# A change to a kernel

A Trainium2 kernel in raw Bass. Each change is traced through the code before it is run; then its result is given, and at the end why.

## The inputs

From the reference program:

~~~python
kernel_name = 'mk_conv_attn_hybrid_d2_conv_nchw1024_r4_29b6e8'
~~~

The reference program's inputs, by name, type and shape:

~~~text
x: float32 [16, 256, 14, 14]
L0_conv_w1: float32 [64, 256, 1, 1]
L0_conv_b1: float32 [64]
L0_conv_g1: float32 [64]
L0_conv_be1: float32 [64]
L0_conv_w2: float32 [64, 64, 3, 3]
L0_conv_b2: float32 [64]
L0_conv_g2: float32 [64]
L0_conv_be2: float32 [64]
L0_conv_w3: float32 [256, 64, 1, 1]
L0_conv_b3: float32 [256]
L0_conv_g3: float32 [256]
L0_conv_be3: float32 [256]
L0_conv_residual_scale: float32 [1]
L1_attn_w_qkv: float32 [256, 768]
L1_attn_w_out: float32 [256, 256]
L1_attn_b_out: float32 [256]
L1_ffn_gate_w: float32 [256, 8]
L1_ffn_gate_b: float32 [8]
L1_ffn_w1: float32 [8, 256, 1024]
L1_ffn_b1: float32 [8, 1024]
L1_ffn_w2: float32 [8, 1024, 256]
L1_ffn_b2: float32 [8, 256]
~~~

## The kernel

This version passes the check below. Parts that the changes do not touch are left out, as marked.

~~~python
from contextlib import ExitStack
import concourse.bass as bass
from concourse import mybir
F32 = mybir.dt.float32
I32 = mybir.dt.int32
FR = mybir.dt.float32r
U32 = mybir.dt.uint32
ALU = mybir.AluOpType
ACT = mybir.ActivationFunctionType
X = mybir.AxisListType.X
B, C, HW, SIDE = 16, 256, 196, 14
TOKENS = B * HW
MID = 64
HALF = HW // 2
TILES = B * 2
CHUNKS = 8
CW = 2 * HW
HEADS, DH = 16, 16
E, FF = 8, 1024
BN_EPS = LN_EPS = 1e-5
COLS = -(-TOKENS // 128)
NONE = E * COLS
ROW = C + E
SLOTS = (2 * TOKENS - E) // 128 + E
W1HI, W1LO, W2HI, W2LO = 0, 2 * FF, 4 * FF, 6 * FF
WSET = 8 * FF
BSET = FF + C
UNITS = 2 * E
UW = 2 * FF
EARLY = 4
LAG = {"in": 0, "norm": 1, "qkv": 2, "soft": 3, "ctx": 4, "out": 5, "norm2": 6}
STEPS = {
    "in": {"vec": ["mix0", "mix1"], "act": ["relu0", "relu1", "keep"], "pe": ["turn"]},
    "norm": {"vec": ["stat0", "stat1", "agg0", "agg1"], "act": ["norm0", "norm1", "xT"], "pe": ["xT"], "pool": ["bias"]},
    "qkv": {"pe": ["v", "q", "k"]},
    "soft": {"vec": ["kmax", "kneg", "qmax", "qsub", "qsum", "qrec", "krec"],
             "act": ["v", "kexp0", "kexp1", "qexp", "kT"], "pe": ["kT"], "pool": ["q"]},
    "ctx": {"vec": ["ctx0", "ctx1"], "act": ["proj"], "pe": ["ctx", "proj"]},
    "out": {"vec": ["add"], "pe": ["out"]},
    "norm2": {"vec": ["stat0", "stat1", "agg0", "agg1"], "act": ["norm0", "norm1", "xT"], "pe": ["xT", "logits"]},
    "root": {"vec": ["eps", "seed", "guess"] + [f"newton{k}{m}" for k in range(3) for m in range(3)] + ["shift"]},
    "route": {"vec": ["bias", "max", "sub", "sum", "rec", "prob", "top0", "top1", "top2", "top3",
                      "at0", "at1", "at2", "at3", "den", "atf", "denr", "one1", "one2", "both", "run0", "comb",
                      "run1", "scale", "run2", "run3", "pos", "pos1", "pos2", "slot1", "slot2", "slots",
                      "column", "row", "places"],
              "act": ["exp"], "pe": ["rank"]},
}
ROUTE_LAG = 8
SLOTS_A = B + 9
HOT_LAG = 11
POOL_HALVES = 14
RING = 6
def after(stage, engine, name, i):
    steps = STEPS[stage][engine]
    return i * len(steps) + steps.index(name) + 1
def moe_block(nc, x, w1t, w2t, w3t, norms, res_scale, wqkv, wout, bout, gate_w, gate_b, ew1, ew2, eb, out):
    split_w = nc.dram_tensor("split_weights", [E, 128, 2, 2 * UW], F32, kind="Internal").ap()
    norm_rows = nc.dram_tensor("normalised_rows", [TOKENS + 128, ROW], F32, kind="Internal").ap()
    ctx = ExitStack()
    with ctx:
        def sb(name, shape, dt=F32):
            return ctx.enter_context(nc.sbuf_tensor(name, shape, dt))
        def sem(name):
            return ctx.enter_context(nc.semaphore(name))
        img = sb("img", [128, B, 4 * HW])
        vecs = sb("vecs", [128, 3, 3, 2])
        bst = sb("bst", [128, 2, CHUNKS, 6])
        bmv = sb("bmv", [128, 2, 2])
        bn = sb("bn", [128, 8, 2])
        rs = sb("rs", [128, 6])
        coef = sb("coef", [128, 3, 2, 2])
        wq = sb("wq", [128, 2, 3 * C])
        wo = sb("wo", [128, 2, C])
        bo2 = sb("bo2", [HALF, 2, C])
        gw = sb("gw", [128, 2, E])
        gb = sb("gb", [HALF, 4, E])
        ident = sb("ident", [128, 128])
        ones = sb("ones", [HALF, 128])
        upper = sb("upper", [HALF, HALF])
        heads = sb("heads", [128, 128])
        iotf = sb("iotf", [128, NONE])
        expert_id = sb("expert_id", [HALF, 4, E])
        expert_row = sb("expert_row", [HALF, 4, E])
        tokid_i = sb("tokid_i", [HALF, TILES], I32)
        tokid = sb("tokid", [HALF, TILES])
        xT = sb("xT", [128, 2, 2, HW])
        stt = sb("stt", [HALF, 2, 2, 2, 6])
        mv = sb("mv", [HALF, 2, 2, 2, 2])
        sm = sb("sm", [HALF, 2, 4, 2, 2])
        qr = sb("qr", [HALF, 2, 3, 2 * HEADS])
        kx = sb("kx", [128, 2, 4, 2])
        lg = sb("lg", [HALF, 2, 4, E])
        rt = sb("rt", [HALF, 12, 4, E])
# ... lines 94 to 126 left out
        with ExitStack() as scope:
            def mem(name, shape, dt=F32):
                return scope.enter_context(nc.sbuf_tensor(name, shape, dt))
# ... lines 130 to 139 left out
            padrow = scope.enter_context(nc.sbuf_tensor("padrow", [128, ROW], F32))
        with ExitStack() as scope:
            def mem(name, shape):
                return scope.enter_context(nc.sbuf_tensor(name, shape, F32))
# ... lines 144 to 162 left out
        ps = ctx.enter_context(nc.psum_tensor("ps", [128, 8, 512], F32))
# ... lines 164 to 179 left out
        S = {st: {en: sem(f"{st}_steps_of_{en}") for en in STEPS[st]} for st in STEPS}
# ... lines 181 to 215 left out
        def wait_for(eng, stage, engine, name, i):
            if i >= 0:
                eng.wait_ge(S[stage][engine], after(stage, engine, name, i))
        def hot_rows(eng, q, between=None):
            g, k = q // 2, q % 2
            wait_for(eng, "route", "vec", "places", g)
            if q:
                eng.wait_ge(s_tmm, q)
            for t in range(4):
                eng.tensor_scalar(hot_row[:, t, :], iotf[0:HALF, 0:128], place[:, g % 2, 1, k, t:t + 1], None,
                                  ALU.is_equal).then_inc(s_hrow, 1)
                if between:
                    between()
        def hot_cols(eng, q, between=None):
            g, k = q // 2, q % 2
            wait_for(eng, "route", "vec", "places", g)
            if q:
                eng.wait_ge(s_tmm, q)
            for t in range(4):
                eng.tensor_scalar(hot_col[:, t, :], iotf[0:HALF, :], place[:, g % 2, 0, k, t:t + 1],
                                  tokid[:, 4 * g + t:4 * g + t + 1], ALU.is_equal, ALU.mult).then_inc(s_hcol, 1)
                if between:
                    between()
        @block.sync
        def _(sp):
# ... lines 241 to 255 left out
            def load_matrix(u):
                if u >= 2:
                    sp.wait_ge(s_lo, u - 1)
                src = ew1[u // 2] if u % 2 == 0 else ew2[u // 2]
                sp.dma_start(raw[u % 2].rearrange("p (k f) -> p k f", k=2 if u % 2 == 0 else 8),
                             src.rearrange("(k p) f -> p k f", p=128)).then_inc(s_raw[u % 2], 16)
            def store_parts(u):
                sp.wait_ge(s_hi, u + 1)
                sp.wait_ge(s_lo, u + 1)
                sp.dma_start(split_w[u // 2, :, u % 2, :],
                             wset[:, (u % 2) * 3 * UW + UW:(u % 2 + 1) * 3 * UW].bitcast(F32)).then_inc(s_split[u % 2], 16)
# ... lines 267 to 275 left out
            def load_part(e, n):
                p, w = e % 2, WSET // WPARTS
                if n or e:
                    sp.wait_ge(s_w, LOAD_E * e + 16 * n)
                if n < WPARTS:
                    sp.dma_start(wset[:, p * WSET + n * w:p * WSET + (n + 1) * w].bitcast(F32),
                                 split_w[e].rearrange("p m n -> p (m n)")[:, n * w:(n + 1) * w]).then_inc(s_w, 16)
                else:
                    sp.dma_start(bset[:, p * BSET:(p + 1) * BSET],
                                 eb[e:e + 1, :].to_broadcast([128, BSET])).then_inc(s_w, 16)
            def load_expert(e):
                for n in range(WPARTS + 1):
                    load_part(e, n)
            sp.wait_ge(s_const, NCONST)
            sp.dma_start(norm_rows[TOKENS:TOKENS + 128, :], padrow[:, :]).then_inc(s_padw, 16)
            sp.dma_start(out[TOKENS:TOKENS + 128, :], padrow[:, 0:C]).then_inc(s_padw, 16)
            def split_step(u):
                store_parts(u)
                if u + 2 < UNITS:
                    load_matrix(u + 2)
            for u in range(EARLY):
                split_step(u)
            for n in range(SLOTS_A):
                if n + EARLY < UNITS:
                    split_step(n + EARLY)
                i = n - LAG["out"]
                if 0 <= i < B:
# ... lines 303 to 305 left out
                if n > ROUTE_LAG and n % 2:
# ... lines 307 to 310 left out
                    sp.dma_start(norm_rows[2 * g * HW:(2 * g + 2) * HW, :].rearrange("(j p) d -> p j d", p=HALF),
                                 rows[:, at:at + 2, :, :].rearrange("p i j d -> p (i j) d")
                                 ).then_inc(s_rows[g % (RING // 2)], 16)
                if n == UNITS - EARLY:
                    for a in range(2):
                        sp.wait_ge(s_split[a], 16 * UNITS // 2)
                if UNITS - EARLY <= n <= UNITS - EARLY + WPARTS:
                    load_part(0, n - UNITS + EARLY)
            load_expert(1)
            sp.wait_ge(s_tab, TAB_STEPS)
# ... lines 321 to 325 left out
        def _(pool):
            count = [0]
            def built(ins):
                ins.then_inc(s_const, 1)
                count[0] += 1
                pool.wait_ge(s_const, count[0])
# ... lines 332 to 359 left out
            def split_rest(u):
                a = u % 2
                pool.wait_ge(s_hi, u + 1)
                pool.tensor_tensor(part_lo[a], raw[a], part_hi[a].bitcast(F32), ALU.subtract).then_inc(s_lo, 1)
            pool.wait_ge(s_wh, 2)
            pool.tensor_tensor(w2l[:, :, :, :], w2s[:, :, :].unsqueeze(2).to_broadcast([128, 9, 2, MID]),
                               w2h[:, :, :, :].bitcast(F32), ALU.subtract).then_inc(s_wl, 1)
            pool.tensor_tensor(w3l[:, :], w3s[:, :], w3h[:, :].bitcast(F32), ALU.subtract).then_inc(s_wl, 1)
            for u in range(2):
                split_rest(u)
            pool.wait_ge(s_lo, 2)
            for c in range(CHUNKS):
                pool.wait_ge(s_ph, CHUNKS + c + 1)
                pool.wait_ge(s_ca, CHUNKS + c + 1)
                at = mid2[MID:128, c * CW:(c + 1) * CW]
                pool.tensor_tensor(at, relu[MID:128, c % 2, :], at.bitcast(F32), ALU.subtract).then_inc(s_pl, 1)
            pool.wait_ge(s_pl, 2 * CHUNKS)
            for u in range(2, EARLY):
                split_rest(u)
            def norm_bias(i):
                wait_for(pool, "norm", "act", "norm1", i)
                t = img[0:HALF, i, 0:2 * C]
                pool.tensor_tensor(t, t, bo2[:, :, :].rearrange("p j d -> p (j d)"), ALU.add).then_inc(S["norm"]["pool"], 1)
            def soft_q(i):
                p = i % 2
                wait_for(pool, "soft", "vec", "qrec", i)
                wait_for(pool, "ctx", "pe", "ctx", i - 2)
                pool.tensor_tensor(qn[:, p, :].rearrange("p (g d) -> p g d", d=DH),
                                   qe[:, p, :].rearrange("p (g d) -> p g d", d=DH),
                                   qr[:, p, 2, :].unsqueeze(2).to_broadcast([HALF, 2 * HEADS, DH]),
                                   ALU.mult).then_inc(S["soft"]["pool"], 1)
            pool.wait_ge(s_wa, 9 * 16)
            for n in range(SLOTS_A):
                if 0 <= n - HOT_LAG < POOL_HALVES:
                    hot_cols(pool, n - HOT_LAG)
                if 0 <= n - LAG["norm"] < B:
                    norm_bias(n - LAG["norm"])
                if 0 <= n - LAG["soft"] < B:
                    soft_q(n - LAG["soft"])
                if n + EARLY < UNITS:
                    split_rest(n + EARLY)
            pool.wait_ge(s_res, 16 * B)
            for a in range(RING // 2):
                pool.wait_ge(s_rows[a], 16 * len(range(a, B // 2, RING // 2)))
            pool.wait_ge(s_padw, 32)
            def gather(i, r):
                pool.wait_ge(s_ids, i + 1)
                if not isinstance(i, int) or i >= 2:
                    pool.wait_ge(s_meta, i - 1)
                    pool.wait_ge(s_eT, i - 1)
                    pool.sem_inc(s_go, 1)
                pool.indirect_dma_start(xr[:, r % 2, :], None, norm_rows,
                                        bass.IndirectOffsetOnAxis(ids[:, r % 4, :], 0)).then_inc(s_xr[r % 2], 16)
            def add_rows(i, r):
                pool.wait_ge(s_y, i + 1)
                pool.wait_ge(s_kept, i + 1)
                if not isinstance(i, int) or i >= 1:
                    pool.wait_ge(s_add, i * 16)
                pool.sem_inc(s_go, 1)
                pool.indirect_dma_start(out, bass.IndirectOffsetOnAxis(ids_add[:, r % 2, :], 0), ys[:, r % 2, :], None,
                                        compute_op=ALU.add).then_inc(s_add, 16)
            def pool_slot(m, r):
                if not isinstance(m, int) or m + 1 < SLOTS:
                    gather(m + 1, r + 1)
                if not isinstance(m, int) or 0 <= m - 2 < SLOTS:
                    add_rows(m - 2, r + 2)
            gather(0, 0)
            for m in range(4):
                pool_slot(m, m)
            with pool.Fori(1, SLOTS // 4 - 1) as g:
                for r in range(4):
                    pool_slot(4 * g + r, r)
            for m in range(SLOTS - 4, SLOTS + 2):
                pool_slot(m, m % 4)
            pool.wait_ge(s_add, 16 * SLOTS)
        @block.scalar
        def _(act):
            def split_leading(u):
                a = u % 2
                act.wait_ge(s_raw[a], 16 * (u // 2 + 1))
                if u >= 2:
                    act.wait_ge(s_split[a], 16 * (u // 2))
                act.copy(part_hi[a], raw[a]).then_inc(s_hi, 1)
            act.wait_ge(s_wc, 16 * NCW)
            act.copy(w2h[:, :, :, :], w2s[:, :, :].unsqueeze(2).to_broadcast([128, 9, 2, MID])).then_inc(s_wh, 1)
            act.copy(w3h[:, :], w3s[:, :]).then_inc(s_wh, 1)
            for u in range(2):
                split_leading(u)
            def apply(layer, c):
                n = layer * CHUNKS + c
                if n >= 2:
                    act.wait_ge(s_pl, n - 1)
                act.activation(relu[:, c % 2, :], ps_chunk(c), ACT.Relu, bias=coef[:, layer, 1, 0:1],
                               scale=coef[:, layer, 0, 0:1]).then_inc(s_ca, 1)
            act.wait_ge(s_fin, 1)
            for c in range(CHUNKS):
                apply(0, c)
            act.wait_ge(s_sp, 1)
            act.activation(rs[:, 2:3], rs[:, 1:2], ACT.Exp, scale=-1.0).then_inc(s_sp, 1)
            act.wait_ge(s_sp, 3)
            act.activation(rs[:, 4:5], rs[:, 3:4], ACT.Ln).then_inc(s_sp, 1)
            for u in range(2, 4):
                split_leading(u)
            act.wait_ge(s_fin, 2)
            for c in range(CHUNKS):
                apply(1, c)
            for c in range(CHUNKS):
                for h in range(2):
                    act.wait_ge(s_conv, 2 * CHUNKS + 2 * c + h + 1)
                    act.copy(img[:, 2 * c:2 * c + 2, (2 + h) * HW:(3 + h) * HW],
                             ps_chunk((2 * c + h) % 8).rearrange("p (b n) -> p b n", b=2)).then_inc(s_ca, 1)
            def in_relu(i):
                p = i % 2
                for k in range(2):
                    wait_for(act, "in", "vec", f"mix{k}", i)
                    act.activation(tc[:, p, k, :], tc[:, p, k, :], ACT.Relu,
                                   bias=coef[:, 2, 1, k:k + 1]).then_inc(S["in"]["act"], 1)
            def in_keep(i):
                wait_for(act, "in", "pe", "turn", i)
                act.copy(img[0:HALF, i, 0:2 * C], psT[0:HALF, :]).then_inc(S["in"]["act"], 1)
            def normalise(stage, which, i, n, out):
                act.wait_ge(S["root"]["vec"], n * len(STEPS["root"]["vec"]))
                for j in range(2):
                    act.activation(out[j], img[0:HALF, i, j * C:(j + 1) * C], ACT.Identity,
                                   scale=sm[:, n % 2, 1, which, j:j + 1],
                                   bias=sm[:, n % 2, 3, which, j:j + 1]).then_inc(S[stage]["act"], 1)
            def norm_norm(i, n):
                wait_for(act, "norm", "pe", "xT", i - 2)
                normalise("norm", 0, i, n, [xh[:, i % 2, j, :] for j in range(2)])
            def norm2_norm(i, n):
                if i >= RING:
                    g = (i - RING) // 2
                    act.wait_ge(s_rows[g % (RING // 2)], 16 * (g // (RING // 2) + 1))
                normalise("norm2", 1, i, n, [rows[:, i % RING, j, 0:C] for j in range(2)])
            def norm_xT(i):
                wait_for(act, "norm", "pe", "xT", i)
                wait_for(act, "qkv", "pe", "k", i - 2)
                act.copy(xT[:, i % 2, :, :].rearrange("p k n -> p (k n)"), psX[:, 0:CW]).then_inc(S["norm"]["act"], 1)
            def soft_v(i):
                wait_for(act, "qkv", "pe", "v", i)
                wait_for(act, "out", "pe", "out", i - 3)
                act.copy(vT[:, i % 3, :, :].rearrange("p k n -> p (k n)"), psV[:, 0:CW]).then_inc(S["soft"]["act"], 1)
            def soft_exps(i):
                p = i % 2
                wait_for(act, "soft", "vec", "kneg", i)
                wait_for(act, "soft", "pe", "kT", i - 2)
                for h in range(2):
                    act.activation(ek[:, p, h, :], psK[:, h * HW:(h + 1) * HW], ACT.Exp, bias=kx[:, p, 1, h:h + 1],
                                   accum_out=kx[:, p, 2, h:h + 1]).then_inc(S["soft"]["act"], 1)
                wait_for(act, "soft", "vec", "qsub", i)
                act.activation(qe[:, p, :], qe[:, p, :], ACT.Exp, scale=float(DH) ** -0.5).then_inc(S["soft"]["act"], 1)
            def soft_kT(i):
                p = i % 2
                wait_for(act, "soft", "pe", "kT", i)
                wait_for(act, "ctx", "pe", "ctx", i - 2)
                act.copy(ekt[:, p, :, :].rearrange("p j d -> p (j d)"), psE[0:HALF, :]).then_inc(S["soft"]["act"], 1)
            def ctx_proj(i):
                wait_for(act, "ctx", "pe", "proj", i)
                wait_for(act, "out", "pe", "out", i - 2)
                act.copy(pr[:, i % 2, :, :].rearrange("p k d -> p (k d)"), psE[:, :]).then_inc(S["ctx"]["act"], 1)
            def norm2_xT(i):
                wait_for(act, "norm2", "pe", "xT", i)
                wait_for(act, "norm2", "pe", "logits", i - 2)
                act.copy(xT2[:, i % 2, :, :].rearrange("p k n -> p (k n)"), psL[:, 0:CW]).then_inc(S["norm2"]["act"], 1)
            def route_exp(g):
                wait_for(act, "route", "vec", "sub", g)
                act.activation(rt[:, 0], rt[:, 0], ACT.Exp).then_inc(S["route"]["act"], 1)
            for n in range(SLOTS_A):
                for stage, do in (("soft", soft_v), ("soft", soft_exps), ("in", in_relu),
                                  ("soft", soft_kT), ("norm2", lambda i: norm2_norm(i, n)),
                                  ("norm", lambda i: norm_norm(i, n)), ("in", in_keep), ("ctx", ctx_proj)):
                    if 0 <= n - LAG[stage] < B:
                        do(n - LAG[stage])
                if n >= ROUTE_LAG and n % 2 == 0 and (n - ROUTE_LAG) // 2 < B // 2:
                    route_exp((n - ROUTE_LAG) // 2)
                if n + EARLY < UNITS:
                    split_leading(n + EARLY)
                for stage, do in (("norm", norm_xT), ("norm2", norm2_xT)):
                    if 0 <= n - LAG[stage] < B:
                        do(n - LAG[stage])
            act.activation(rs[:, 2:3], rs[:, 1:2], ACT.Gelu)
            act.wait_ge(s_tab, TAB_STEPS)
            def pick_ids(i, r):
                column = act.value_load(tbi[0:1, 1, bass.ds(i, 1)], min_val=0, max_val=NONE)
                act.copy(ids[:, r % 4, :], table_ids[:, bass.ds(column, 1)]).then_inc(s_ids, 1)
            def keep_ids(i, r):
                act.wait_ge(s_ids, i + 1)
                if not isinstance(i, int) or i >= 2:
                    act.wait_ge(s_add, 16 * i - 16)
                act.copy(ids_add[:, r % 2, :], ids[:, r % 4, :]).then_inc(s_kept, 1)
            def turned(i, p):
                act.wait_ge(s_eT, i + 1)
                act.copy(xrTh[:, p, :], ps[:, 0, 0:C]).then_inc(s_xhi, 1)
            def gelu(i, p):
                for h in range(2):
                    act.wait_ge(s_hb, 2 * i + h + 1)
                    act.activation(hb[:, p, h * 512:(h + 1) * 512], hb[:, p, h * 512:(h + 1) * 512],
                                   ACT.Gelu).then_inc(s_ge, 1)
            def turned_hidden(i, p):
                for h in range(2):
                    act.wait_ge(s_hT, 2 * i + h + 1)
                    act.copy(hTh[:, p, h * 512:(h + 1) * 512], ps[:, 3 + h, :]).then_inc(s_hhi, 1)
            def act_slot(m, r):
                st = isinstance(m, int)
                p = r % 2
                if not st or 0 <= m - 2 < SLOTS:
                    turned_hidden(m - 2, p)
                if not st or m < SLOTS:
                    turned(m, p)
                if not st or m + 2 < SLOTS:
                    if not st or m >= 2:
                        act.wait_ge(s_kept, m - 1)
                    pick_ids(m + 2, r + 2)
                if not st or 0 <= m - 1 < SLOTS:
                    gelu(m - 1, 1 - p)
                    keep_ids(m - 1, r + 3)
            pick_ids(0, 0)
            pick_ids(1, 1)
            for m in range(4):
                act_slot(m, m)
            with act.Fori(1, SLOTS // 4 - 1) as g:
                for r in range(4):
                    act_slot(4 * g + r, r)
            for m in range(SLOTS - 4, SLOTS + 2):
                act_slot(m, m % 4)
        @block.tensor
        def _(pe):
            pe.wait_ge(s_w1, 32)
            for c in range(CHUNKS):
                if c % 2 == 0:
                    pe.wait_ge(s_x[c // 2], 32)
                for k in range(2):
                    last = pe.matmul(ps_chunk(c), w1s[:, k, :], img[:, 2 * c:2 * c + 2, k * HW:(k + 1) * HW],
                                     start=(k == 0), stop=(k == 1))
                last.then_inc(s_conv, 1)
            pv = pad[:, :].rearrange("p (b r c) -> p b r c", b=B, c=16)
            pe.wait_ge(s_wl, 2)
            for c in range(CHUNKS):
                pe.wait_ge(s_pl, c + 1)
                for t in range(9):
                    r, d = t // 3, t % 3
                    for n, w in enumerate((w2h, w2l)):
                        last = pe.matmul(ps_chunk(c), w[:, t, :, :].rearrange("p a o -> p (a o)"),
                                         pv[:, 2 * c:2 * c + 2, r:r + SIDE, d:d + SIDE],
                                         start=(t == 0 and n == 0), stop=(t == 8 and n == 1))
                last.then_inc(s_conv, 1)
            for c in range(CHUNKS):
                for h in range(2):
                    n = 2 * c + h
                    pe.wait_ge(s_ca, CHUNKS + n + 1 if n < 8 else 2 * CHUNKS + n - 7)
                    pe.wait_ge(s_pl, CHUNKS + c + 1)
                    for k, w in enumerate((w3h, w3l)):
                        last = pe.matmul(ps_chunk(n % 8), w[:, h * 128:(h + 1) * 128], mid2[:, c * CW:(c + 1) * CW],
                                         start=(k == 0), stop=(k == 1))
                    last.then_inc(s_conv, 1)
            pe.wait_ge(s_wa, 9 * 16)
            pe.wait_ge(s_const, NCONST)
            pe.wait_ge(s_ca, 4 * CHUNKS)
            def in_turn(i):
                p = i % 2
                wait_for(pe, "in", "act", "relu1", i)
                wait_for(pe, "in", "act", "keep", i - 1)
                if i > HOT_LAG:
                    pe.wait_ge(s_tadd, i - HOT_LAG)
                for j in range(2):
                    for k in range(2):
                        last = pe.transpose(psT[0:HALF, j * C + k * 128:j * C + (k + 1) * 128],
                                            tc[:, p, k, j * HALF:(j + 1) * HALF], ident[:, :])
                last.then_inc(S["in"]["pe"], 1)
            def norm_xT(i):
                p = i % 2
                wait_for(pe, "norm", "act", "norm1", i)
                wait_for(pe, "norm", "act", "xT", i - 1)
                for k in range(2):
                    for j in range(2):
                        last = pe.transpose(psX[:, k * HW + j * HALF:k * HW + (j + 1) * HALF],
                                            xh[:, p, j, k * 128:(k + 1) * 128], ident[0:HALF, 0:HALF])
                last.then_inc(S["norm"]["pe"], 1)
            def qkv_q(i):
                p = i % 2
                wait_for(pe, "norm", "act", "xT", i)
                wait_for(pe, "soft", "vec", "qsub", i - 1)
                for j in range(2):
                    for k in range(2):
                        last = pe.matmul(psQ[0:HALF, j * C:(j + 1) * C], xT[:, p, k, j * HALF:(j + 1) * HALF],
                                         wq[:, k, 0:C], start=(k == 0), stop=(k == 1))
                last.then_inc(S["qkv"]["pe"], 1)
            def qkv_kv(i, dst, off, free):
                p = i % 2
                wait_for(pe, "norm", "act", "xT", i)
                wait_for(pe, "soft", "act", free, i - 1)
                for h in range(2):
                    for k in range(2):
                        last = pe.matmul(dst[:, h * HW:(h + 1) * HW], wq[:, k, off + h * 128:off + (h + 1) * 128],
                                         xT[:, p, k, :], start=(k == 0), stop=(k == 1))
                last.then_inc(S["qkv"]["pe"], 1)
            def soft_kT(i):
                p = i % 2
                wait_for(pe, "soft", "act", "kexp1", i)
                wait_for(pe, "ctx", "act", "proj", i - 2)
                for j in range(2):
                    for h in range(2):
                        last = pe.transpose(psE[0:HALF, j * C + h * 128:j * C + (h + 1) * 128],
                                            ek[:, p, h, j * HALF:(j + 1) * HALF], ident[:, :])
                last.then_inc(S["soft"]["pe"], 1)
            def ctx_ctx(i):
                p = i % 2
                wait_for(pe, "soft", "act", "kT", i)
                wait_for(pe, "soft", "pool", "q", i)
                wait_for(pe, "out", "vec", "add", i - 1)
                for h in range(2):
                    for j in range(2):
                        last = pe.matmul(psC[:, h * 128:(h + 1) * 128], ekt[:, p, j, h * 128:(h + 1) * 128],
                                         qn[:, p, j * C + h * 128:j * C + (h + 1) * 128], start=(j == 0), stop=(j == 1))
                last.then_inc(S["ctx"]["pe"], 1)
            def ctx_proj(i):
                p = i % 2
                wait_for(pe, "ctx", "vec", "ctx1", i)
                wait_for(pe, "soft", "act", "kT", min(i + 1, B - 1))
                for h in range(2):
                    last = pe.matmul(psE[:, h * C:(h + 1) * C], cT[:, p, h, :], wo[:, h, :], start=True, stop=True)
                last.then_inc(S["ctx"]["pe"], 1)
            def out_out(i):
                wait_for(pe, "ctx", "act", "proj", i)
                for j in range(2):
                    for h in range(2):
                        last = pe.matmul(psC[0:HALF, j * C:(j + 1) * C], vT[:, i % 3, h, j * HALF:(j + 1) * HALF],
                                         pr[:, i % 2, h, :], start=(h == 0), stop=(h == 1))
                last.then_inc(S["out"]["pe"], 1)
            def norm2_xT(i):
                wait_for(pe, "norm2", "act", "norm1", i)
                wait_for(pe, "norm2", "act", "xT", i - 1)
                if i % 2 == 0:
                    wait_for(pe, "route", "vec", "bias", i // 2 - 1)
                for k in range(2):
                    for j in range(2):
                        last = pe.transpose(psL[:, k * HW + j * HALF:k * HW + (j + 1) * HALF],
                                            rows[:, i % RING, j, k * 128:(k + 1) * 128], ident[0:HALF, 0:HALF])
                last.then_inc(S["norm2"]["pe"], 1)
            def norm2_logits(i):
                wait_for(pe, "norm2", "act", "xT", i)
                wait_for(pe, "route", "vec", "bias", i // 2 - 1)
                for j in range(2):
                    at = CW + ((i % 2) * 2 + j) * E
                    for k in range(2):
                        last = pe.matmul(psL[0:HALF, at:at + E], xT2[:, i % 2, k, j * HALF:(j + 1) * HALF],
                                         gw[:, k, :], start=(k == 0), stop=(k == 1))
                last.then_inc(S["norm2"]["pe"], 1)
            def route_rank(g):
                wait_for(pe, "route", "vec", "run3", g)
                wait_for(pe, "norm2", "act", "xT", min(2 * g + 3, B - 1))
                pe.matmul(psL[0:HALF, CW + 32:CW + 64], upper[:, :], rt[:, 4].rearrange("p t e -> p (t e)"),
                          start=True, stop=False)
                pe.matmul(psL[0:HALF, CW + 32:CW + 64], ones[:, 0:HALF],
                          run[:, g % 2, 0:4, :].rearrange("p t e -> p (t e)"),
                          start=False, stop=True).then_inc(S["route"]["pe"], 1)
            def table_half(q):
                wait_for(pe, "in", "act", "keep", min(q + HOT_LAG, B - 1))
                if q:
                    pe.wait_ge(s_tadd, q)
                for t in range(4):
                    pe.wait_ge(s_hrow, 4 * q + t + 1)
                    pe.wait_ge(s_hcol, 4 * q + t + 1)
                    last = pe.matmul(psT[:, 0:NONE], hot_row[:, t, :], hot_col[:, t, :], start=(t == 0), stop=(t == 3))
                last.then_inc(s_tmm, 1)
            for n in range(SLOTS_A + 3):
                if n > HOT_LAG:
                    table_half(n - HOT_LAG - 1)
                if n == SLOTS_A - 1:
                    wait_for(pe, "route", "vec", "run3", B // 2 - 1)
                    pe.matmul(psX[:, 0:E], ones[:, :], run[:, (B // 2) % 2, 0, :], start=True, stop=True).then_inc(s_cntp, 1)
                for stage, do in (("out", out_out), ("qkv", lambda i: qkv_kv(i, psV, 2 * C, "v"))):
                    if 0 <= n - LAG[stage] < B:
                        do(n - LAG[stage])
                if n >= ROUTE_LAG + 2 and n % 2 == 0 and n < SLOTS_A:
                    route_rank((n - ROUTE_LAG - 2) // 2)
                for stage, lag, do in (("norm2", 1, norm2_logits), ("soft", 0, soft_kT), ("ctx", 0, ctx_ctx), ("qkv", 0, qkv_q),
                                       ("in", 0, in_turn), ("ctx", 0, ctx_proj), ("qkv", 0, lambda i: qkv_kv(i, psK, C, "kexp1")),
                                       ("norm", 0, norm_xT), ("norm2", 0, norm2_xT)):
                    if 0 <= n - LAG[stage] - lag < B:
                        do(n - LAG[stage] - lag)
            def x_turn(i, p, late):
                pe.wait_ge(s_xr[p], (i // 2 + 1) * 16 if isinstance(i, int) else late)
                if not isinstance(i, int) or i >= 1:
                    pe.wait_ge(s_xlo, i)
                for k in range(2):
                    last = pe.transpose(ps[:, 0, k * 128:(k + 1) * 128], xr[:, p, k * 128:(k + 1) * 128], ident[:, :])
                last.then_inc(s_eT, 1)
            def products(dst, hi, lo, parts, column, to_rest, width):
                for k in range(parts):
                    for n, (rows_k, rest) in enumerate(((hi, 0), (hi, to_rest), (lo, 0))):
                        last = pe.matmul(dst, rows_k[:, k * 128:(k + 1) * 128], wset[:, bass.ds(column(k) + rest, width)],
                                         start=(k == 0 and n == 0), stop=(k == parts - 1 and n == 2))
                return last
            def expert_of(i):
                return pe.value_load(tbi[0:1, 0, bass.ds(i, 1)], min_val=0, max_val=E - 1)
            def experts_of(g):
                six = pe.value_load(packedi[0:1, bass.ds(g, 1)], min_val=0, max_val=8 ** 6 - 1)
                return [(six >> (3 * n)) & (E - 1) for n in range(6)]
            def hidden(i, p, e):
                off = (e & 1) * WSET
                pe.wait_ge(s_xlo, i + 1)
                for h in range(2):
                    if not isinstance(i, int) or i >= 1:
                        pe.wait_ge(s_hb, 2 * i - 1 + h)
                    products(ps[:, 1 + h, :], xrTh[:, p, :], xrTl[:, p, :], 2,
                             lambda k: off + W1HI + k * FF + h * 512, W1LO - W1HI, 512).then_inc(s_h, 1)
            def h_turn(i, p):
                for h in range(2):
                    pe.wait_ge(s_ge, 2 * i + h + 1)
                    if not isinstance(i, int) or i >= 1:
                        pe.wait_ge(s_hlo, 2 * i - 1 + h)
                    for k in range(4):
                        last = pe.transpose(ps[:, 3 + h, k * 128:(k + 1) * 128],
                                            hb[:, p, h * 512 + k * 128:h * 512 + (k + 1) * 128], ident[:, :])
                    last.then_inc(s_hT, 1)
            def expert_out(i, p, e):
                off = (e & 1) * WSET
                pe.wait_ge(s_hlo, 2 * i + 2)
                if not isinstance(i, int) or i >= 1:
                    pe.wait_ge(s_y1, i)
                products(ps[:, 5, 0:C], hTh[:, p, :], hTl[:, p, :], 8,
                         lambda k: off + W2HI + k * C, W2LO - W2HI, C).then_inc(s_yp, 1)
            pe.wait_ge(s_tab, TAB_STEPS)
            def pe_slot(m, p, before=None, e=None, late=None):
                st = isinstance(m, int)
                if st:
                    e = expert_of(m - 1) if 0 <= m - 1 < SLOTS else None
                    before = expert_of(m - 2) if m >= 2 else None
                if not st or 0 <= m - 2 < SLOTS:
                    h_turn(m - 2, p)
                if not st or m < SLOTS:
                    x_turn(m, p, late)
                if e is not None:
                    hidden(m - 1, 1 - p, e)
                if not st or 0 <= m - 2 < SLOTS:
                    expert_out(m - 2, p, before)
            for m in range(4):
                pe_slot(m, m % 2)
            with pe.Fori(1, SLOTS // 4) as g:
                of = experts_of(g)
                for q in range(4):
                    pe_slot(4 * g + q, q % 2, of[q], of[q + 1], g * 32 + (q // 2) * 16 + 16)
            pe_slot(SLOTS, 0)
            pe_slot(SLOTS + 1, 1)
        @block.vector
        def _(dve):
            V, I = nc.vector, s_sp
            done = [0]
            def chain(ins):
                ins.then_inc(s_cst, 1)
                done[0] += 1
                dve.wait_ge(s_cst, done[0])
            def coefficients(m, parts, halves, mult=None):
                P, H = slice(0, parts), slice(0, halves)
                for h in range(halves):
                    chain(V.bn_aggr(bmv[P, h, :], bst[P, h, :, :].rearrange("p c s -> p (c s)")))
                mean, var = bmv[P, H, 0], bmv[P, H, 1]
                v, y, t, d = (bn[P, n, H] for n in range(4))
                chain(V.tensor_scalar(v, var, BN_EPS, None, ALU.add))
                chain(V.tensor_scalar(y.bitcast(I32), v.bitcast(I32), 1, -1, ALU.logical_shift_right, ALU.bitwise_xor))
                chain(V.tensor_tensor(d, mean, vecs[P, m, 0, H], ALU.add))
                chain(V.tensor_scalar(y.bitcast(I32), y.bitcast(I32), MAGIC, None, ALU.add))
                for n in range(3):
                    chain(V.tensor_tensor(t, y, y, ALU.mult))
                    chain(V.scalar_tensor_tensor(out=t, in0=t, scalar=-0.5, in1=v, op0=ALU.mult, op1=ALU.mult))
                    chain(V.scalar_tensor_tensor(out=y, in0=t, scalar=1.5, in1=y, op0=ALU.add, op1=ALU.mult))
                V.tensor_tensor(d, vecs[P, m, 0, H], d, ALU.subtract)
                chain(V.tensor_tensor(coef[P, m, 0, H], y, vecs[P, m, 1, H], ALU.mult))
                chain(V.tensor_tensor(d, d, coef[P, m, 0, H], ALU.mult))
                last = V.tensor_tensor(coef[P, m, 1, H], d, vecs[P, m, 2, H], ALU.add)
                if mult is not None:
                    chain(last)
                    last = V.tensor_scalar(coef[P, m, :, :], coef[P, m, :, :], mult, None, ALU.mult)
                last.then_inc(s_fin, 1)
            for c in range(CHUNKS):
                dve.wait_ge(s_conv, c + 1)
                chain(V.bn_stats(bst[:, 0, c, :], ps_chunk(c)))
            dve.wait_ge(s_wc, 16 * NCW)
            coefficients(0, 128, 1)
            pv = pad[:, :].rearrange("p (b r c) -> p b r c", b=B, c=16)
            dve.wait_ge(s_const, 1)
            for c in range(CHUNKS):
                dve.wait_ge(s_ca, c + 1)
                inside = pv[:, 2 * c:2 * c + 2, 1:15, 1:15]
                src = relu[:, c % 2, :].rearrange("p (b r c) -> p b r c", b=2, c=SIDE)
                V.tensor_copy(inside, src).then_inc(s_ph, 1)
                dve.wait_ge(s_ph, c + 1)
                V.tensor_tensor(inside[MID:128], src[MID:128], inside[MID:128].bitcast(F32),
                                ALU.subtract).then_inc(s_pl, 1)
            V.scalar_tensor_tensor(out=rs[:, 1:2], in0=rs[:, 0:1], scalar=-1.0, in1=rs[:, 0:1], op0=ALU.mult,
                                   op1=ALU.max).then_inc(s_sp, 1)
            for c in range(CHUNKS):
                dve.wait_ge(s_conv, CHUNKS + c + 1)
                chain(V.bn_stats(bst[:, 0, c, :], ps_chunk(c)))
                if c == 0:
                    dve.wait_ge(s_sp, 2)
                    V.tensor_scalar(rs[:, 3:4], rs[:, 2:3], 1.0, None, ALU.add).then_inc(s_sp, 1)
            coefficients(1, 128, 1)
            for c in range(CHUNKS):
                dve.wait_ge(s_ca, CHUNKS + c + 1)
                V.tensor_copy(mid2[:, c * CW:(c + 1) * CW], relu[:, c % 2, :]).then_inc(s_ph, 1)
            for c in range(CHUNKS):
                for h in range(2):
                    dve.wait_ge(s_ca, 2 * CHUNKS + 2 * c + h + 1)
                    chain(V.bn_stats(bst[:, h, c, :], img[:, 2 * c:2 * c + 2, (2 + h) * HW:(3 + h) * HW]))
# ... lines 866 to 873 left out
            def fill():
                for one in chains:
                    next(one, None)
            def in_mix(i):
                p = i % 2
                wait_for(dve, "in", "pe", "turn", i - 2)
                for k in range(2):
                    V.scalar_tensor_tensor(out=tc[:, p, k, :], in0=img[:, i, (2 + k) * HW:(3 + k) * HW],
                                           scalar=coef[:, 2, 0, k:k + 1], in1=img[:, i, k * HW:(k + 1) * HW],
                                           op0=ALU.mult, op1=ALU.add).then_inc(S["in"]["vec"], 1)
                    fill()
            def stats(stage, which, i, n):
                p = n % 2
                for j in range(2):
                    V.bn_stats(stt[:, which, p, j, :], img[0:HALF, i, j * C:(j + 1) * C]).then_inc(S[stage]["vec"], 1)
                    fill()
                for j in range(2):
                    wait_for(dve, stage, "vec", f"stat{j}", i)
                    V.bn_aggr(mv[:, which, p, j, :], stt[:, which, p, j, :]).then_inc(S[stage]["vec"], 1)
                fill()
                wait_for(dve, stage, "vec", "agg1", i)
            def inverse_roots(n, lo, hi):
                def root(ins):
                    ins.then_inc(S["root"]["vec"], 1)
                    r[0] += 1
# ... lines 899 to 952 left out
            def ctx_ctx(i):
                p = i % 2
                wait_for(dve, "soft", "vec", "krec", i)
                wait_for(dve, "ctx", "pe", "ctx", i)
                for h in range(2):
                    V.scalar_tensor_tensor(out=cT[:, p, h, :], in0=psC[:, h * 128:(h + 1) * 128],
                                           scalar=kx[:, p, 3, h:h + 1], in1=heads[:, :],
                                           op0=ALU.mult, op1=ALU.mult).then_inc(S["ctx"]["vec"], 1)
            def out_add(i):
                wait_for(dve, "out", "pe", "out", i)
                wait_for(dve, "norm", "pool", "bias", i)
                V.tensor_tensor(img[0:HALF, i, 0:2 * C], psC[0:HALF, :], img[0:HALF, i, 0:2 * C],
                                ALU.add).then_inc(S["out"]["vec"], 1)
            r = [0]
            def over(v, k=E):
                return v.unsqueeze(2).to_broadcast([HALF, 4, k])
            L, one1, one2, both, comb, pos = (rt[:, n] for n in (0, 2, 3, 4, 5, 6))
            def step(name, g, reads=None):
                if reads is not None:
                    wait_for(dve, "route", "vec", reads, g)
                assert after("route", "vec", name, g) == done_r[0] + 1
                done_r[0] += 1
                return S["route"]["vec"], 1
# ... lines 976 to 1025 left out
                def run_step(t, reads):
                    sig = step(f"run{t}", g, reads)
                    dst = run[:, g % 2, t + 1, :] if t < 3 else run[:, (g + 1) % 2, 0, :]
                    V.tensor_tensor(dst, run[:, g % 2, t, :], both[:, t, :], ALU.add).then_inc(*sig)
# ... lines 1030 to 1069 left out
            def add_table(q):
                dve.wait_ge(s_tmm, q + 1)
                if q:
                    dve.wait_ge(s_tadd, q)
                V.tensor_tensor(table[:, 0:NONE], psT[:, 0:NONE], table[:, 0:NONE], ALU.add).then_inc(s_tadd, 1)
            tab = [0]
            def link(ins):
                ins.then_inc(s_tab, 1)
                tab[0] += 1
# ... lines 1079 to 1188 left out
                if n == SLOTS_A - 1:
                    chains[0] = tile_table()
                for _ in chains[1]:
                    next(chains[0], None)
                if 0 <= n - HOT_LAG < B:
                    hot_rows(dve, n - HOT_LAG, fill)
                    if n - HOT_LAG >= POOL_HALVES:
                        hot_cols(dve, n - HOT_LAG, fill)
            for q in range(SLOTS_A - HOT_LAG - 1, B):
                if q > SLOTS_A - HOT_LAG - 1:
                    hot_rows(dve, q, fill)
                    hot_cols(dve, q, fill)
                add_table(q)
            for _ in chains[0]:
                pass
            dve.wait_ge(s_tadd, B)
            link(V.tensor_scalar(table_pad[:, :], table[:, :], 0.0, spare[:, 0:1], ALU.is_equal, ALU.mult))
            dve.wait_ge(s_tab, tab[0])
            link(V.scalar_tensor_tensor(out=table_ids[:, :], in0=table_pad[:, :], scalar=-1.0, in1=table[:, :],
                                        op0=ALU.add, op1=ALU.add))
            assert tab[0] == TAB_STEPS, tab[0]
            def turned_hidden(i, p):
                for h in range(2):
                    dve.wait_ge(s_hhi, 2 * i + h + 1)
                    part = slice(h * 512, (h + 1) * 512)
                    V.tensor_tensor(hTl[:, p, part], ps[:, 3 + h, :], hTh[:, p, part].bitcast(F32),
                                    ALU.subtract).then_inc(s_hlo, 1)
            def turned(i, p, e):
                dve.wait_ge(s_w, e * LOAD_E + LOAD_E)
                dve.wait_ge(s_xhi, i + 1)
                V.tensor_tensor(xrTl[:, p, :], ps[:, 0, 0:C], xrTh[:, p, :].bitcast(F32), ALU.subtract).then_inc(s_xlo, 1)
            def expert_of(i):
                return dve.value_load(tbi[0:1, 0, bass.ds(i, 1)], min_val=0, max_val=E - 1)
            def experts_of(g):
                six = dve.value_load(packedi[0:1, bass.ds(g, 1)], min_val=0, max_val=8 ** 6 - 1)
                return [(six >> (3 * n)) & (E - 1) for n in range(6)]
            def bias_hidden(i, p, e):
                off = (e & 1) * BSET
                for h in range(2):
                    dve.wait_ge(s_h, 2 * i + h + 1)
                    V.tensor_tensor(hb[:, p, h * 512:(h + 1) * 512], ps[:, 1 + h, :],
                                    bset[:, bass.ds(off + h * 512, 512)], ALU.add).then_inc(s_hb, 1)
            def finish(i, p, e):
                off = (e & 1) * BSET
                dve.wait_ge(s_yp, i + 1)
                V.tensor_tensor(yb[:, p, :], ps[:, 5, 0:C], bset[:, bass.ds(off + FF, C)], ALU.add).then_inc(s_y1, 1)
                if not isinstance(i, int) or i >= 2:
                    dve.wait_ge(s_add, i * 16 - 16)
                dve.wait_ge(s_y1, i + 1)
                dve.wait_ge(s_meta, i + 1)
                V.tensor_scalar(ys[:, p, :], yb[:, p, :], meta[:, p:p + 1], None, ALU.mult).then_inc(s_y, 1)
            def keep_row_ends(i, p, late):
                dve.wait_ge(s_xr[p], (i // 2 + 1) * 16 if isinstance(i, int) else late)
                if not isinstance(i, int) or i >= 2:
                    dve.wait_ge(s_y, i - 1)
                if not isinstance(i, int) or i >= 1:
                    dve.wait_ge(s_meta, i)
                V.tensor_tensor(wsel[:, :], xr[:, p, C:ROW],
                                is_expert[:, bass.ds(i, 1), :].rearrange("p a e -> p (a e)"), ALU.mult).then_inc(s_ws, 1)
                dve.wait_ge(s_ws, i + 1)
                V.tensor_reduce(meta[:, p:p + 1], wsel[:, :], X, ALU.add).then_inc(s_meta, 1)
            def vec_slot(m, p, before=None, e=None, now=None, late=None):
                st = isinstance(m, int)
                if st:
                    e = expert_of(m - 1) if 0 <= m - 1 < SLOTS else None
                    before = expert_of(m - 2) if m >= 2 else None
                    now = expert_of(m) if m < SLOTS else None
                if not st or 0 <= m - 2 < SLOTS:
                    turned_hidden(m - 2, p)
                if not st or m < SLOTS:
                    turned(m, p, now)
                if e is not None:
                    bias_hidden(m - 1, 1 - p, e)
                if not st or 0 <= m - 2 < SLOTS:
                    finish(m - 2, p, before)
                if not st or m < SLOTS:
                    keep_row_ends(m, p, late)
            for m in range(4):
                vec_slot(m, m % 2)
            with dve.Fori(1, SLOTS // 4) as g:
                of = experts_of(g)
                for q in range(4):
                    vec_slot(4 * g + q, q % 2, of[q], of[q + 1], of[q + 2], g * 32 + (q // 2) * 16 + 16)
            vec_slot(SLOTS, 0)
            vec_slot(SLOTS + 1, 1)
NCONST = 28
WPARTS = 8
LOAD_E = 16 * (WPARTS + 1)
NCW = 6
MAGIC = 0x5F3759DF + 1
TAB_STEPS = 26
_NAMES = ["x", "w1t", "w2t", "w3t", "norms", "res_scale", "wqkv", "wout", "bout", "gate_w", "gate_b", "ew1", "ew2", "eb"]
def kernel(x, L0_conv_w1, L0_conv_b1, L0_conv_g1, L0_conv_be1, L0_conv_w2, L0_conv_b2, L0_conv_g2, L0_conv_be2,
           L0_conv_w3, L0_conv_b3, L0_conv_g3, L0_conv_be3, L0_conv_residual_scale, L1_attn_w_qkv, L1_attn_w_out,
           L1_attn_b_out, L1_ffn_gate_w, L1_ffn_gate_b, L1_ffn_w1, L1_ffn_b1, L1_ffn_w2, L1_ffn_b2):
    import numpy as np
    import concourse.bacc as bacc
    from concourse.bass_utils import run_bass_kernel_spmd
    vectors = [[L0_conv_b1, L0_conv_g1, L0_conv_be1], [L0_conv_b2, L0_conv_g2, L0_conv_be2],
               [L0_conv_b3, L0_conv_g3, L0_conv_be3]]
    norms = np.zeros((128, 3, 3, 2), np.float32)
    for n, v in enumerate(vectors[0]):
        norms[0:MID, 0, n, 0] = norms[MID:128, 0, n, 0] = np.asarray(v)
        norms[0:MID, 1, n, 0] = norms[MID:128, 1, n, 0] = np.asarray(vectors[1][n])
    for n, v in enumerate(vectors[2]):
        norms[:, 2, n, :] = np.asarray(v).reshape(2, 128).T
    values = [
        np.asarray(x).reshape(B, C, HW),
        np.asarray(L0_conv_w1).reshape(MID, C).T,
        np.asarray(L0_conv_w2).transpose(2, 3, 1, 0),
        np.asarray(L0_conv_w3).reshape(C, MID).T, norms,
        L0_conv_residual_scale, L1_attn_w_qkv, L1_attn_w_out, L1_attn_b_out,
        L1_ffn_gate_w, L1_ffn_gate_b, L1_ffn_w1, L1_ffn_w2,
        np.concatenate([np.asarray(L1_ffn_b1), np.asarray(L1_ffn_b2)], axis=1),
    ]
    nc = bacc.Bacc("TRN2", target_bir_lowering=False, num_devices=1)
    arrays, args = {}, []
    for name, value in zip(_NAMES, values):
        a = np.ascontiguousarray(value)
        arrays[f"in_{name}"] = a
        args.append(nc.dram_tensor(f"in_{name}", a.shape, mybir.dt.from_np(a.dtype), kind="ExternalInput").ap())
    args.append(nc.dram_tensor("out_0", (TOKENS + 128, C), F32, kind="ExternalOutput").ap())
    moe_block(nc, *args)
    r = run_bass_kernel_spmd(nc, [arrays], core_ids=[0])
    tokens = np.asarray(r.results[0]["out_0"])[:TOKENS]
    return np.ascontiguousarray(tokens.reshape(B, HW, C).transpose(0, 2, 1)).reshape(B, C, SIDE, SIDE)
~~~

## The check

Each version is built for the chip and then run in the instruction-level simulator with its race detector on. The run must end, and the outputs must be finite and agree with the reference within bounds. A version can fail by a data race, a semaphore race, a deadlock, NaN or inf, wrong values, a read of memory that it has not written, or a refusal by the build. The simulator fills memory that was never written with NaN and refuses most reads of bytes that still belong to an earlier tile.

## Change 1, to the kernel above

~~~diff
--- before.py
+++ after.py
@@ -27,7 +27,7 @@
 BSET = FF + C
 UNITS = 2 * E
 UW = 2 * FF
-EARLY = 4
+EARLY = 5
 LAG = {"in": 0, "norm": 1, "qkv": 2, "soft": 3, "ctx": 4, "out": 5, "norm2": 6}
 STEPS = {
     "in": {"vec": ["mix0", "mix1"], "act": ["relu0", "relu1", "keep"], "pe": ["turn"]},
~~~

### Trace

1. The diff has one hunk: `EARLY = 4` becomes 5. The name is used by SP (`for u in range(EARLY)`, `n + EARLY < UNITS`, `n == UNITS - EARLY`, `load_part(0, n - UNITS + EARLY)`), by Pool (`for u in range(2, EARLY)`, `n + EARLY`) and by ACT (`n + EARLY` only). Buffers: `raw[0/1]`, `part_hi`, `part_lo`, DRAM `split_w`. Semaphores: s_raw, s_hi, s_lo, s_split, s_w. No shape or allocation changes.

2. Which units does each engine process? SP steps u=0..4 before its loop, then u=5 at n=0 up to u=15 at n=10: 16 units. Pool does `range(2)`, then 2,3,4, then 5..15: 16 units. ACT does `range(2)`, then `for u in range(2, 4): split_leading(u)`, a literal 4, then 5..15. ACT never runs `split_leading(4)`: 15 units, s_hi ends at 15.

3. Who raises s_hi to 5? The first four copies bring it to 4. Pool's `split_rest(4)` sits before its main loop and waits `s_hi, u + 1` = 5. The next increment is ACT's `split_leading(5)` at n=0. That one waits `s_raw[1]` >= 48 and `s_split[1]` >= 32, then copies raw[1] to part_hi[1]. ACT reaches it through in_relu(0) and in_keep(0), which need DVE mix and PE turn. Pool's earlier s_pl increments for chunks 0..7 come before its split_rest(2), so conv can finish while Pool stands at u=4. No cycle here.

4. Is load 5 available? SP `split_step(3)` runs store_parts(3) (s_hi 4, s_lo 4), then load_matrix(5) with s_lo >= 4. Both are met by units 0..3, so s_raw[1] reaches 48 and stores 1 and 3 bring s_split[1] to 32. s_hi becomes 5 from the odd buffer.

5. Pool then executes `part_lo[0] = raw[0] - part_hi[0]` for u=4. Is its read of raw[0] ordered after load_matrix(4)? That DMA is issued in split_step(2) and signals s_raw[0] to 48. The only printed wait for 48 there would be `split_leading(4)`, now absent; the next s_raw[0] wait is 64, in split_leading(6), which comes after s_hi=5. Pool itself waits on no s_raw. The chain behind s_hi=5 contains a wait for load 5's completion, not one for load 4's own count.

6. Does the shared SP queue close that? Load 4 is issued before load 5. The Trainium skill's DMA page states that completion is not FIFO per issuing engine, and that an earlier transfer through the same engine and queue may still be writing. So it is doubtful whether load 5 arriving proves anything about load 4's bytes. No wait on load 4's own count orders the DMA write of raw[0] before Pool's read.

7. And the write of part_lo[0]? store_parts(2) reads the `wset` span holding even hi and lo parts and signals s_split[0] to 32. The wait for 32 on s_split[0] was in split_leading(4) as well. ACT's u=5 checks s_split[1] only. Pool's write of part_lo[0] therefore follows no wait on store 2's own count: a second such pair.

8. Values: part_hi[0] still holds matrix 2's leading part when unit 4 is stored, so split_w for expert 2 would have a wrong W1. That could only be seen at the output comparison.

9. Following trips: s_lo=5 lets SP store 4 and load 6. ACT at n=1 waits s_raw[0] >= 64 and s_split[0] >= 48, both reachable, and s_hi becomes 6. Pool's split_rest(5) takes 6. Middle trip u=10: Pool needs s_hi 11, given by ACT's copy 11, which needs load 11 (s_lo >= 10, after Pool's unit 9). It runs on. Last: Pool's split_rest(15) needs s_hi 16, but the total is 15. Pool stops for ever, and SP stops in store_parts(15). This deadlock is certain, but it lies at loop trip n=10.

10. The remaining uses: UNITS-EARLY=11, load_part n=11..19 gives parts 0..8, inside SLOTS_A=25. Those indices are right. The omitted SP lines 241-255 precede these definitions and cannot supply ACT's missing wait; inverse_roots, route_* and tile_table are partly omitted and do not bear on it.

11. Ranking: the accesses to raw[0] and part_lo[0] occur at unit 4, before the main loop of Pool, and no wait on load 4's or store 2's own count orders them. The hang on s_hi=16 comes about ten units later, and wrong values later still. Forecast: the race detector reports a data race first; the deadlock is the alternative if same-queue DMAs were taken as ordered.

Verdict before the run: it fails with a data race (chance of passing: 2 in 100).

### Result

The version deadlocked.

~~~text
DeadlockException: Deadlock detected!
simulate(): machine quiescent with 17 timeline(s) still parked — deadlock:
  core 0 I-1333: parked on SemWait { wait: SyncWait { sync_type: semaphore, id: 117, ant_name: Some("in_steps_of_vec"), wait_mode: sem_ge_imm, wait_value: Some(25), wait_reg: None }, receive_overhead_ns: 8 }
  core 0 I-169: parked on SemWait { wait: SyncWait { sync_type: semaphore, id: 156, ant_name: Some("leading_part_made"), wait_mode: sem_ge_imm, wait_value: Some(16), wait_reg: None }, receive_overhead_ns: 0 }
  core 0 I-2797: parked on SemWait { wait: SyncWait { sync_type: semaphore, id: 145, ant_name: Some("one_hot_columns"), wait_mode: sem_ge_imm, wait_value: Some(1), wait_reg: None }, receive_overhead_ns: 29 }
  core 0 I-583: parked on SemWait { wait: SyncWait { sync_type: semaphore, id: 156, ant_name: Some("leading_part_made"), wait_mode: sem_ge_imm, wait_value: Some(16), wait_reg: None }, receive_overhead_ns: 35 }
[cut]
~~~

## Trying a fix

Steps 2 and 9 found this: both waits on "leading_part_made" (s_hi) for 16 lack ACT's unit 4. "one_hot_columns" at 1 is PE behind Pool. A repair must supply `split_leading(4)`, after ACT's `apply(1, c)`, on which Pool's unit 2, and thus load 4, depends.

~~~diff
--- before.py
+++ after.py
@@ -469,4 +469,6 @@
                     act.copy(img[:, 2 * c:2 * c + 2, (2 + h) * HW:(3 + h) * HW],
                              ps_chunk((2 * c + h) % 8).rearrange("p (b n) -> p b n", b=2)).then_inc(s_ca, 1)
+            for u in range(4, EARLY):
+                split_leading(u)
             def in_relu(i):
                 p = i % 2
~~~

ACT now makes 16 copies, and unit 4 waits for load 4 and store 2, which also orders Pool's accesses to `raw[0]` and `part_lo[0]` through s_hi. Extending `range(2, 4)` instead would deadlock before `apply(1, c)`. At the new place Pool can reach unit 2 without further ACT work. The first load of expert 0, one trip earlier, still waits for all stores; a conflict in left-out lines is the small remaining risk. Chance of passing: 92 in 100.

The patched version passed the check.

The run confirms that sixteen copies let the kernel finish with right values; the patched version was not run on a chip. The patch cures the fault and keeps `EARLY = 5`. ACT makes copy 4 only after its `img` copies of the conv products. The early place right after `apply(1, c)` was not tried. The literal 4 in `range(2, 4)` remains: an `EARLY` of 3 would copy unit 3 twice.

## Why change 1 failed

The rule that decides the case comes from the code and the result: a `wait_ge` above the total of all increments never passes. Before the change the literal in ACT's `range(2, 4)` agreed with `EARLY = 4`, so ACT's loop took unit 4 at n=0 and the increments matched the last wait. A chip would hang too (not run).

The trace in hindsight. Step 9 found the exact deadlock. Step 11 ranked it below a race because the accesses that it took as unordered "occur at unit 4", assuming that the checker reports them and does so first.

The result names no race. Within one queue of one DMA engine a later packet's write comes after an earlier packet's read, but not after its write. Step 6's pair, with load 4's write, is not ordered by that rule, but load 5's full count may cover it, since each engine's increment lands after that engine's earlier writes. Step 7 is less sure: store 2's read may be ordered before later completions on the same engines. The shortfall of one increment was certain either way, and step 11 itself named the deadlock as the alternative.

The Trainium skill's DMA page asks for a wait on the completion of the DMA whose bytes are used, and the failing version lacks that wait. The page also has each engine's increment land after that engine's earlier writes, so whether the accesses of steps 5 to 7 would go wrong on a chip is not shown. The patched version has the waits: `split_leading(4)` waits for `s_raw[0]` at 48 and `s_split[0]` at 32 before it raises `s_hi` for Pool.

Step 8 overstates: once load 4 has landed, Pool subtracts the same stale `part_hi[0]` that is stored, so high plus low still nearly gives the matrix. The loss would be precision, from an oversized low part and the omitted low-by-low product.

To carry over. When a constant that splits work between a prologue and a loop changes, list the units each engine covers and look for literals that duplicate it; then compare the total increments with the last wait. A certain shortfall there should outrank a race that is only possible. Before adding a missing unit to a prologue, check which later work of the same engine its waits depend on.
